# A change to a kernel

A Trainium2 kernel in raw Bass. Each change is traced through the code before it is run; then its result is given, and at the end why.

## The inputs

From the reference program:

~~~python
kernel_name = 'mk_seq_preln_d1_jaxref_r8_221f88'
~~~

The reference program's inputs, by name, type and shape:

~~~text
L0_attn_x: float32 [4, 1024, 128]
L0_attn_dn_g: float32 [128]
L0_attn_dn_b: float32 [128]
L0_attn_gates_w: float32 [128, 384]
L0_attn_gates_b: float32 [384]
L0_attn_lr_w: float32 [128, 1]
L0_attn_lr_b: float32 [1]
L0_attn_out_w: float32 [128, 128]
L0_attn_out_b: float32 [128]
L0_attn_mn_g: float32 [128]
L0_attn_mn_b: float32 [128]
L0_attn_w1: float32 [128, 128]
L0_attn_b1: float32 [128]
L0_attn_w2: float32 [128, 128]
L0_attn_b2: float32 [128]
L0_ffn_gate_w: float32 [8, 128]
L0_ffn_expert_w: float32 [8, 128, 128]
~~~

## The kernel

This version passes the check below. Parts that the changes do not touch are left out, as marked.

~~~python
from contextlib import ExitStack
import concourse.bass as bass
from concourse import mybir
P = 128
Q = 32
EPS = 1e-5
ALU = mybir.AluOpType
ACT = mybir.ActivationFunctionType
AX_X = mybir.AxisListType.X
AX_XY = mybir.AxisListType.XY
F32 = mybir.dt.float32
I32 = mybir.dt.int32
def delta_block_kernel(
    nc: bass.Bass,
    x: bass.AP, dn_g: bass.AP, dn_b: bass.AP, gates_w: bass.AP, gates_b: bass.AP,
    lr_w: bass.AP, lr_b: bass.AP, out_w: bass.AP, out_b: bass.AP,
    mn_g: bass.AP, mn_b: bass.AP, w1: bass.AP, b1: bass.AP, w2: bass.AP, b2: bass.AP,
    gate_w: bass.AP, expert_w: bass.AP,
    out: bass.AP,
):
    NS, L, C = x.shape
    E, F, _ = expert_w.shape
    T = L // P
    NB = P // Q
    TN = T * NS
    NG = 2
    TG = T // NG
    GN = TG * NS
    VW = C + 1
    EH = E // 2
    KW = Q // 2
    assert C == P and F == P and NS == 4 and TN == Q and E == 8 and GN == KW
    PARTS = ((0, 1), (1, 2), (2, 3), (3, 4), (4, 6), (6, 8))
    PART = [j for j, (lo, hi) in enumerate(PARTS) for _ in range(lo, hi)]
    ALL, LOW, HIGH = (0, 1, 2, 3), (0, 1), (2, 3)
    XH_POOL = [()] + [LOW] * (TG - 1) + [(0, 1, 2)] * TG
    XH_ACT = [LOW] + [(2,)] * (TG - 1) + [()] * TG
    XH_DVE = [HIGH] + [(3,)] * (T - 1)
    x_v = x.rearrange("n (t p) c -> p t n c", p=P)
    out_v = out.rearrange("n (t p) c -> p t n c", p=P)
    with ExitStack() as ctx:
        def sb(name, shape, dtype=F32):
            return ctx.enter_context(nc.sbuf_tensor(name, shape, dtype))
        def sem(name):
            return ctx.enter_context(nc.semaphore(name))
        ps = ctx.enter_context(nc.psum_tensor("ps", [P, 8, 512], F32))
        def tiles(bank):
            return ps[:, bank, :].rearrange("p (n c) -> p n c", n=NS)
        def rows(t):
            return t.rearrange("p n c -> p (n c)")
        ident = sb("ident", [P, P])
        cent = sb("cent", [P, P])
        epsc, onec = sb("epsc", [P, 1]), sb("onec", [P, 1])
        oner = sb("oner", [1, P])
        pm = sb("pm", [P, 2])
        wall, gall = sb("wall", [P, 3 * C + 1]), sb("gall", [P, 3 * C + 1])
        ball = sb("ball", [1, 3 * C + 1])
        bob = sb("bob", [P, C])
        bmean = sb("bmean", [P, P])
        wvc, wqT = sb("wvc", [P, VW]), sb("wqT", [P, C])
        wo, w1s, w2s, b2s = sb("wo", [P, C]), sb("w1s", [P, C]), sb("w2s", [P, C]), sb("b2s", [P, C])
        cols = sb("cols", [P, 8])
        dng, dnb, bkc, mng, mnb, b1c, dgb, kb = [cols[:, j:j + 1] for j in range(8)]
        vec = sb("vec", [1, 6, P])
        gw = sb("gw", [E, C])
        gwT = sb("gwT", [P, E])
        ew = sb("ew", [P, E, C])
        ewT, ewC = sb("ewT", [P, E, F]), sb("ewC", [P, E * F + E])
        COLS = (slice(0, 2 * F), slice(2 * F, 5 * F + E), slice(5 * F + E, 8 * F + E))
        x_all = sb("x_all", [P, T, NS, C])
        h_all = sb("h_all", [P, T, NS, C])
        xnT_all = sb("xnT_all", [P, T, NS, P])
        kT_all = sb("kT_all", [P, T, NS, P])
        k_all = sb("k_all", [P, T, NS, C])
        v_all = sb("v_all", [P, T, NS, VW])
        gg_all = sb("gg_all", [P, T, NS, P])
        tt_all = sb("tt_all", [P, T, NS, P])
        da_all = sb("da_all", [2 * Q, T, NS, 2 * Q])
        st = sb("st", [P, 3, T, NS, 6])
        mv = sb("mv", [P, 3, T, NS, 2])
        ab, sd = sb("ab", [P, T, 2, NS]), sb("sd", [P, T, 2, NS])
        rr, nb = sb("rr", [P, T, 2, NS]), sb("nb", [P, T, 2, NS])
        sd2, rr2 = sb("sd2", [P, 2, T, NS]), sb("rr2", [P, 2, T, NS])
        nb2 = sb("nb2", [P, T, NS])
        gd = [sb(f"gd{g}", [P, GN, Q]) for g in range(NG)]
        lt, lts = sb("lt", [P, Q, Q]), sb("lts", [P, Q, Q])
        xi = [sb(f"xi{g}", [P, Q, KW]) for g in range(NG)]
# ... lines 88 to 102 left out
        hid = [k_all[:, 4], k_all[:, 5]]
        x1T = [kT_all[:, 0], kT_all[:, 1]]
        sel = [kT_all[:, 2], kT_all[:, 3]]
        mx = [sb(f"mx{s}", [P, NS]) for s in range(2)]
# ... lines 107 to 130 left out
        odd_sent, zero_sent, two_sent, rest_sent = [[sem(f"{name}_sent{g}") for g in range(NG)]
                                                    for name in ("odd", "zero", "two", "rest")]
        wq_mm, wq_ready, gate_mm, gate_ready = sem("wq_mm"), sem("wq_ready"), sem("gate_mm"), sem("gate_ready")
        ewT_mm, ewT_ready, ewC_mm, ewC_ready = sem("ewT_mm"), sem("ewT_ready"), sem("ewC_mm"), sem("ewC_ready")
        tt_act = sem("tt_act")
        ya_mm, yb_mm, za_mm, zb_mm, y64_mm, t12_mm = (sem("ya_mm"), sem("yb_mm"), sem("za_mm"), sem("zb_mm"),
# ... lines 137 to 142 left out
        h_dve, h_pool, xb2_ready = sem("h_dve"), sem("h_pool"), sem("xb2_ready")
        lrw_last, mm_ready, mw_mm, gn_mm = sem("lrw_last"), sem("mm_ready"), sem("mw_mm"), sem("gn_mm")
        mw_ready, gn_ready = [[sem(f"{name}_ready{pair}") for pair in range(2)] for name in ("mw", "gn")]
        dl_mm, h2_ready, xb_ready = sem("dl_mm"), sem("h2_ready"), sem("xb_ready")
        hst_done, hmv_done, hsd_done, hrr_done, hnb_done = (sem("hst_done"), sem("hmv_done"), sem("hsd_done"),
                                                            sem("hrr_done"), sem("hnb_done"))
        tn_ready, tT_mm, tT_ready = sem("tn_ready"), sem("tT_mm"), sem("tT_ready")
        hid_mm, hid_ready, out_mm, x1_ready = sem("hid_mm"), sem("hid_ready"), sem("out_mm"), sem("x1_ready")
        x1T_mm, x1T_ready, max_done, mask_ready = (sem("x1T_mm"), sem("x1T_ready"), sem("max_done"),
                                                   sem("mask_ready"))
        xst_done, xmv_done, xsd_done, xrr_done = sem("xst_done"), sem("xmv_done"), sem("xsd_done"), sem("xrr_done")
        ex_mm, picked, default_set, scaled, added, last_added, stored = (
            sem("ex_mm"), sem("picked"), sem("default_set"), sem("scaled"), sem("added"), sem("last_added"), sem("stored"))
        def parts(j):
            m, w = Q - 1 - j, j // 2 + 1
            top = m if m * w < Q else (m + 1) // 2
            return [(half, lo, hi) for half, lo, hi in ((0, j + 1, j + 1 + top), (1, j + 1 + top, Q)) if hi > lo]
        ELIM = 4 + sum(2 * len(parts(j)) for j in range(Q - 1))
        def expert(e):
            if e < 2:
                return ps[:, 3, :].rearrange("p (n c) -> p n c", n=2)[:, :, e * F:e * F + F]
            if e < 5:
                return ps[:, 4:6, E + (e - 2) * F:E + (e - 1) * F]
            return ps[:, 6:8, (e - 5) * F:(e - 4) * F]
        block = ctx.enter_context(nc.Block())
        def earlier(eng, semaphore, value):
            if value > 0:
                eng.wait_ge(semaphore, value)
        def joined(eng, pair, t):
            if t > TG:
                eng.wait_ge(pair[1], t - TG)
            elif t > 0:
                eng.wait_ge(pair[0], t)
        def diagonal(t):
            return t[:, :, :].rearrange("p a b -> p (a b)")[:, 0:Q * Q:Q + 1]
        def span(of):
            return slice(of[0], of[-1] + 1)
        def upto(t, of):
            return NS * t + of[-1] + 1
        def by_block(t, g, r, b, lo=0, hi=TG):
            return t[r, TG * g + lo:TG * g + hi, :, Q * b:Q * b + Q].rearrange("p t n c -> p (t n) c")
        def both(n):
            return ps[:, 4 + n // 2, 2 * C * (n % 2):2 * C * (n % 2) + 2 * C]
        @block.sync
        def _(sp):
# ... lines 188 to 190 left out
            for t in range(1, T):
                sp.dma_start(x_all[:, t], x_v[:, t]).then_inc(x_loaded[t], 16)
                if t < 3:
                    e = slice(E - EH * t, E - EH * (t - 1))
                    sp.dma_start(ew[:, e, :], ew_v[:, e, :]).then_inc(ew_loaded[t - 1], 16)
            for dst, src in ((wall[:, 0:C], gates_w[:, 0:C]), (wall[:, 2 * C:3 * C], gates_w[:, 2 * C:3 * C]),
                             (wall[:, 3 * C:3 * C + 1], lr_w), (ball[:, 0:3 * C], gates_b.unsqueeze(0)),
                             (ball[:, 3 * C:3 * C + 1], lr_b.unsqueeze(0))):
                sp.dma_start(dst, src).then_inc(v_loaded, 16)
            sp.dma_start(gw[:, :], gate_w).then_inc(e_loaded, 16)
            for dst, src in ((wo[:, :], out_w), (w1s[:, :], w1), (w2s[:, :], w2), (bob[:, :], out_b.partition_broadcast(P)),
                             (b2s[:, :], b2.partition_broadcast(P)), (vec[:, 3], mn_g.unsqueeze(0)),
                             (vec[:, 4], mn_b.unsqueeze(0)), (vec[:, 5], b1.unsqueeze(0))):
                sp.dma_start(dst, src).then_inc(w_loaded, 16)
            for t in range(T):
                if t == TG - 1:
                    continue
                sp.wait_ge(g_ready, t + 1)
                for b in LOW if t == TG - 2 else range(NB):
                    r = slice(Q * b, Q * b + Q)
                    sp.dma_start(gd[t // TG][r, t % TG * NS:t % TG * NS + NS, :],
                                 gg_all[r, t, :, Q * b:Q * b + Q]).then_inc(gd_sent[t // TG], 16)
            sp.wait_ge(tt_clear, 2)
            for g in range(NG):
                def turned(b, lo):
                    r = slice(Q * b, Q * b + Q)
                    return by_block(tt_all, g, r, b, lo), dT_all[g][r, lo * NS:GN]
                def plain(b, lo):
                    r = slice(Q * b, Q * b + Q)
                    return by_block(da_all, g, r, b, lo), d_all[g][r, lo * NS:GN]
                sp.wait_ge(d_done, g + 1)
                dst, src = plain(1, 0)
                sp.dma_start(dst, src).then_inc(rest_sent[g], 16)
                sp.wait_ge(dT_done, g + 1)
                for (dst, src), sent in ((turned(2, 0), two_sent), (turned(1, 1), odd_sent), (turned(3, 1), odd_sent),
                                         (turned(0, 0), rest_sent), (plain(0, 1), zero_sent)):
                    sp.dma_start(dst, src).then_inc(sent[g], 16)
            for t in range(T - 1):
                sp.wait_ge(added, t + 1)
# ... lines 230 to 236 left out
        def _(pool):
# ... lines 238 to 268 left out
            def xb2_(t):
                pool.wait_ge(h_pool, t + 1)
                pool.wait_ge(h_dve, t + 1)
                nc.gpsimd.tensor_tensor(x_all[:, t], x_all[:, t], b2s[:, :].unsqueeze(1).broadcast_to([P, NS, C]),
                                        ALU.add).then_inc(xb2_ready, 1)
            def xb_(t, of=ALL):
                pool.wait_ge(h2_ready, upto(t, of))
                pool.wait_ge(xb2_ready, t + 1)
                nc.gpsimd.tensor_tensor(x_all[:, t, span(of)], x_all[:, t, span(of)], h_all[:, t, span(of)],
                                        ALU.add).then_inc(xb_ready, len(of))
            def add_(t):
                pool.wait_ge(scaled, t + 1)
                n = span(LOW if t == T - 1 else ALL)
                nc.gpsimd.tensor_tensor(x_all[:, t, n], x_all[:, t, n], sel[t % 2][:, n], ALU.add).then_inc(added, 1)
# ... lines 283 to 298 left out
        def _(act):
            for dst, src in ((vec[:, 0], dn_g.unsqueeze(0)), (vec[:, 1], dn_b.unsqueeze(0)),
                             (vec[:, 2], gates_b[C:2 * C].unsqueeze(0))):
                act.dma_start(dst, src).then_inc(g_loaded, 16)
            act.dma_start(wall[:, C:2 * C], gates_w[:, C:2 * C]).then_inc(k_loaded, 16)
            def root(j):
                lo, hi = PARTS[j]
                act.wait_ge(ab_done, j + 1)
                nc.scalar.activation(sd[:, lo:hi, 1], ab[:, lo:hi, 1], ACT.Sqrt).then_inc(sd_done, 1)
            def xh_(t):
                act.wait_ge(nb_done, PART[t] + 1)
                for n in XH_ACT[t]:
                    nc.scalar.activation(xh[:, t, n], x_all[:, t, n], ACT.Identity, bias=nb[:, t, 1, n:n + 1],
                                         scale=rr[:, t, 1, n:n + 1]).then_inc(xh_act, 1)
            def xnT_(t):
                act.wait_ge(xT_mm, t + 1)
                nc.scalar.activation(rows(xnT_all[:, t]), ps[:, 0, :], ACT.Identity, bias=onec[:, 0:1]).then_inc(xnT_ready, 1)
            def kT_(t):
                act.wait_ge(kT_mm, t + 1)
                nc.scalar.activation(rows(kT_all[:, t]), ps[:, 1, :], ACT.Identity, bias=kb).then_inc(kT_ready, 1)
            def k_(t):
                act.wait_ge(k_mm, t + 1)
                nc.scalar.copy(rows(k_all[:, t]), ps[:, 4 + t // TG, :]).then_inc(k_ready, 1)
            def last_blocks():
                t = TG - 1
                act.wait_ge(g_mm, t + 1)
                for b in (2, 3):
                    r = slice(Q * b, Q * b + Q)
                    last = nc.scalar.copy(gd[0][r, t * NS:GN, :], tiles(2 + t % 2)[r, :, Q * b:Q * b + Q])
                last.then_inc(gd_act, 1)
            def gg_(t):
                act.wait_ge(g_mm, t + 1)
                if t == TG - 1:
                    act.wait_ge(gd_copied, 1)
                nc.scalar.copy(rows(gg_all[:, t]), ps[:, 2 + t % 2, :]).then_inc(g_ready, 1)
                if t == TG - 2:
                    act.wait_ge(g_ready, t + 1)
                    r = slice(3 * Q, 4 * Q)
                    nc.scalar.copy(gd[0][r, t * NS:t * NS + NS, :], gg_all[r, t, :, 3 * Q:4 * Q]).then_inc(gd_act, 1)
            def v_(t):
                b = 4 if t == T - 1 else 2 * (t % 2)
                act.wait_ge(v_mm, t + 1)
                nc.scalar.copy(v_all[:, t].rearrange("p (b n) c -> p b (n c)", b=2), ps[:, b:b + 2, 0:2 * VW]).then_inc(v_ready, 1)
            def nkl_(g):
                act.wait_ge(lt_done, g + 1)
                nc.scalar.activation(nkl[g][:], diagonal(lt), ACT.Sqrt).then_inc(nkl_done, 1)
# ... lines 345 to 354 left out
            for t in range(T):
# ... lines 356 to 370 left out
                if t == TG - 1:
                    last_blocks()
                else:
                    gg_(t)
                if t == 0:
                    root(3)
                if t == TG:
                    nkl_(0)
                if t == TG + 1:
                    act.wait_ge(wv_mm, 1)
                    nc.scalar.copy(wvc[:], ps[:, 5, 32:32 + VW]).then_inc(wv_ready, 1)
            def ewT_(q):
                act.wait_ge(ewT_mm, q + 1)
                nc.scalar.copy(ewT[:, EH * q:EH * q + EH, :].rearrange("p e f -> p (e f)"), ps[:, 6 + q, :]).then_inc(ewT_ready, 1)
            def wq_():
                act.wait_ge(wq_mm, 1)
                nc.scalar.copy(gwT[:], ps[:, 5, 320:320 + E])
                nc.scalar.copy(wqT[:], ps[:, 5, 192:192 + C]).then_inc(wq_ready, 1)
                nc.scalar.copy(cols[:, 3:6], ps[:, 5, 16:19]).then_inc(last_cols, 1)
            def gate_():
                act.wait_ge(gate_mm, 1)
                nc.scalar.copy(ewC[:, 2 * F:2 * F + E], ps[:, 5, 328:328 + E]).then_inc(gate_ready, 1)
            def ewC_(q):
                act.wait_ge(ewC_mm, q + 1)
                if q == 0:
                    nc.scalar.copy(ewC[:, 0:2 * F], ps[:, 6, 0:2 * F])
                    last = nc.scalar.copy(ewC[:, 2 * F + E:4 * F + E], ps[:, 6, 2 * F:4 * F])
                else:
                    last = nc.scalar.copy(ewC[:, 4 * F + E:8 * F + E], ps[:, 7, :])
                last.then_inc(ewC_ready, 1)
            def plain_place(g):
                act.wait_ge(d_done, g + 1)
                nc.scalar.copy(by_block(da_all, g, slice(0, Q), 0, 0, 1), d_all[g][0:Q, 0:NS]).then_inc(tt_act, 1)
            def odd_place(g):
                act.wait_ge(dT_done, g + 1)
                act.wait_ge(tt_clear, 2)
                for b in (1, 3):
                    r = slice(Q * b, Q * b + Q)
                    last = nc.scalar.copy(by_block(tt_all, g, r, b, 0, 1), dT_all[g][r, 0:NS])
                last.then_inc(tt_act, 1)
            def ya(t):
                act.wait_ge(ya_mm, t + 1)
                nc.scalar.copy(yT[t % 2][0:Q].rearrange("p n c -> p (n c)"), ps[0:Q, 6, 0:NS * Q]).then_inc(ya_ready, 1)
            def yb(t):
                act.wait_ge(yb_mm, t + 1)
                nc.scalar.copy(yT[t % 2][2 * Q:3 * Q].rearrange("p n c -> p (n c)"),
                               ps[2 * Q:3 * Q, 7, 0:NS * Q]).then_inc(yb_ready[0], 1)
            def za(t):
                act.wait_ge(za_mm, t + 1)
                nc.scalar.mul(tt_all[0:Q, t, :, Q:2 * Q], ps[0:Q, 6, NS * Q:2 * NS * Q].rearrange("p (n c) -> p n c", n=NS), -1.0)
                nc.scalar.mul(da_all[Q:2 * Q, t, :, 0:Q],
                              ps[Q:2 * Q, 6, 2 * NS * Q:3 * NS * Q].rearrange("p (n c) -> p n c", n=NS), -1.0).then_inc(za_ready, 1)
            def zb(t):
                act.wait_ge(zb_mm, t + 1)
                nc.scalar.mul(tt_all[2 * Q:3 * Q, t, :, 3 * Q:4 * Q],
                              ps[2 * Q:3 * Q, 7, NS * Q:2 * NS * Q].rearrange("p (n c) -> p n c", n=NS),
                              -1.0).then_inc(zb_ready[0], 1)
            def y64_(t):
                act.wait_ge(y64_mm, t + 1)
                nc.scalar.copy(rows(y64[t % 2][:, :, :]), ps[0:2 * Q, 7, 0:2 * NS * Q]).then_inc(y64_ready, 1)
            def t12(t):
                act.wait_ge(t12_mm, t + 1)
                nc.scalar.mul(tt_all[0:2 * Q, t, :, 2 * Q:4 * Q],
                              ps[0:2 * Q, 7, 2 * NS * Q:4 * NS * Q].rearrange("p (n c) -> p n c", n=NS),
                              -1.0).then_inc(t12_ready[0], 1)
            def rv0(n):
                act.wait_ge(nk_done, 1)
                act.wait_ge(v_ready, 1)
                nc.scalar.mul(rv[:, n], v_all[:, 0, n, 0:C], nk[0][:, n:n + 1]).then_inc(rv_ready, 1)
# ... lines 440 to 470 left out
            def w_(t, n):
                act.wait_ge(w_mm, t * NS + n + 1)
                nc.scalar.copy(ww[t % 2][:, n, 0:C], ps[:, n, C:2 * C]).then_inc(w_ready, 1)
            def lrw(t, n):
                act.wait_ge(w_ready, t * NS + n + 1)
                nc.scalar.mul(ww[t % 2][:, n, C:2 * C], ww[t % 2][:, n, 0:C], v_all[:, t, n, C:VW]).then_inc(lrw_ready, 1)
            def s_(t, pair):
                act.wait_ge(s_mm, 2 * t + pair + 1)
                nc.scalar.copy(sm[:, 2 * pair:2 * pair + 2],
                               ps[:, 4 + pair, :].rearrange("p (n c) -> p n c", n=2)[:, :, 0:C]).then_inc(s_ready, 1)
# ... lines 481 to 512 left out
            for t in range(TG - 1, T - 1):
# ... lines 514 to 525 left out
                if t == TG - 1:
# ... lines 527 to 531 left out
                    nc.scalar.activation(sd[:, :, 0], ab[:, :, 0], ACT.Sqrt).then_inc(first_sd, 1)
                else:
                    za(t + 1)
                    s_(t, 0)
# ... lines 536 to 541 left out
            for pair, of in enumerate((LOW, HIGH)):
                act.wait_ge(m_mm, pair + 1)
                nc.scalar.copy(mm[:, span(of)], ps[:, 4 + pair, :].rearrange("p (n c) -> p n c", n=2)[:, :, C:2 * C]
                               ).then_inc(mm_ready, 1)
            act.wait_ge(mw_mm, 1)
            nc.scalar.copy(mw[:, 0:2], tiles(6)[:, 0:2]).then_inc(mw_ready[0], 1)
            def hroot(t, of=ALL):
                act.wait_ge(hmv_done, upto(t, of))
                nc.scalar.activation(sd2[:, 0, t, span(of)], mv[:, 1, t, span(of), 1], ACT.Sqrt,
                                     bias=epsc[:, 0:1]).then_inc(hsd_done, len(of))
            def xroot(t):
                act.wait_ge(xmv_done, t + 1)
                nc.scalar.activation(sd2[:, 1, t], mv[:, 2, t, :, 1], ACT.Sqrt, bias=epsc[:, 0:1]).then_inc(xsd_done, 1)
            def tn_(t, of):
                act.wait_ge(hnb_done, upto(t, of))
                earlier(act, tT_mm, NS * (t - 1))
                for n in of:
                    nc.scalar.activation(tn[t % 2][:, n], h_all[:, t, n], ACT.Identity, bias=nb2[:, t, n:n + 1],
                                         scale=rr2[:, 0, t, n:n + 1]).then_inc(tn_ready, 1)
            def tT_(t, of=ALL, bank=1):
                act.wait_ge(tT_mm, upto(t, of))
                earlier(act, hid_mm, NS * (t - 1))
                nc.scalar.activation(rows(tT[t % 2][:, span(of)]), rows(tiles(bank)[:, span(of)]), ACT.Identity, bias=mnb,
                                     scale=mng).then_inc(tT_ready, len(of))
            def hid_(t, of=ALL, bank=2):
                act.wait_ge(hid_mm, upto(t, of))
                earlier(act, out_mm, NS * (t - 1))
                nc.scalar.activation(rows(hid[t % 2][:, span(of)]), rows(tiles(bank)[:, span(of)]), ACT.Relu,
                                     bias=b1c).then_inc(hid_ready, len(of))
            def x1T_(t, of=ALL, bank=1):
                act.wait_ge(x1T_mm, upto(t, of))
                nc.scalar.copy(rows(x1T[t % 2][:, span(of)]), rows(tiles(bank)[:, span(of)])).then_inc(x1T_ready, len(of))
            def default(t, pair):
                i = 2 * t + pair
                act.wait_ge(ex_mm, 3 * i + 1)
                earlier(act, added, t - 1)
                nc.scalar.copy(sel[t % 2][:, 2 * pair:2 * pair + 2], expert(0)).then_inc(default_set, 1)
            def scale(t, of=ALL):
                act.wait_ge(picked, (E - 1) * (2 * t + of[-1] // 2 + 1))
                act.wait_ge(xrr_done, t + 1)
                for n in of:
                    last = nc.scalar.mul(sel[t % 2][:, n], sel[t % 2][:, n], rr2[:, 1, t, n:n + 1])
                last.then_inc(scaled, 1)
            hroot(0, LOW)
            tn_(0, LOW)
            hroot(0, HIGH)
            act.wait_ge(last_cols, 1)
            tT_(0, LOW)
            tn_(0, HIGH)
            hid_(0, LOW)
            tT_(0, HIGH, 6)
            hroot(1)
            hid_(0, HIGH, 7)
# ... lines 595 to 619 left out
        def _(dve):
# ... lines 621 to 627 left out
            def stats(t):
                dve.wait_ge(x_loaded[t], 16)
                for n in range(NS):
                    if t == 0 and n == 2:
                        dve.wait_ge(x_half, 16)
                    last = nc.vector.bn_stats(st[:, 0, t, n], x_all[:, t, n])
                last.then_inc(stats_done, 1)
            def aggr(j):
                lo, hi = PARTS[j]
                dve.wait_ge(stats_done, hi)
                for t in range(lo, hi):
                    for n in range(NS):
                        last = nc.vector.bn_aggr(mv[:, 0, t, n], st[:, 0, t, n])
                last.then_inc(mv_done, 1)
                dve.wait_ge(mv_done, j + 1)
                nc.vector.tensor_scalar(ab[:, lo:hi, 1], mv[:, 0, lo:hi, :, 1], 1.0 + EPS, EPS * EPS, ALU.mult,
                                        ALU.add).then_inc(ab_done, 1)
            def scales(j):
                lo, hi = PARTS[j]
                dve.wait_ge(sd_done, j + 1)
                nc.vector.reciprocal(rr[:, lo:hi, 1], sd[:, lo:hi, 1]).then_inc(rr_done, 1)
                if lo < TG:
                    dve.wait_ge(rr_done, j + 1)
                    nc.vector.scalar_tensor_tensor(nb[:, lo:hi, 1], mv[:, 0, lo:hi, :, 0], -1.0, rr[:, lo:hi, 1],
                                                   ALU.mult, ALU.mult).then_inc(nb_done, 1)
            def xh_(t):
                dve.wait_ge(rr_done, PART[t] + 1)
                for n in XH_DVE[t]:
                    nc.vector.tensor_scalar(xh[:, t, n], x_all[:, t, n], mv[:, 0, t, n, 0:1], rr[:, t, 1, n:n + 1],
                                            ALU.subtract, ALU.mult).then_inc(xh_dve, 1)
# ... lines 658 to 703 left out
            def prepare(g):
                if g == 0:
                    dve.wait_ge(gd_sent[0], 16 * (NB * (TG - 2) + len(LOW)))
                    dve.wait_ge(gd_copied, 1)
                    dve.wait_ge(gd_act, 2)
# ... lines 709 to 748 left out
            def plain_(g):
                dve.wait_ge(elim, ELIM * (g + 1))
                nc.vector.transpose(d_all[g][:].rearrange("p t (k q) -> p k q t", q=2),
                                    xi[g][:].rearrange("p r k -> p k r")).then_inc(d_done, 1)
            def turned(g):
                dve.wait_ge(d_done, g + 1)
                nc.vector.transpose(dT_all[g][:].rearrange("p t r -> p (t r)"),
                                    d_all[g][:].rearrange("p t r -> p (t r)")).then_inc(dT_done, 1)
            def norms(g):
                dve.wait_ge(nkl_done, g + 1)
                nc.vector.transpose(nk[g][:], nkl[g][:]).then_inc(nk_done, 1)
            def yb(t):
                dve.wait_ge(yb_mm, t + 1)
                nc.vector.tensor_copy(yT[t % 2][2 * Q:3 * Q].rearrange("p n c -> p (n c)"),
                                      ps[2 * Q:3 * Q, 7, 0:NS * Q]).then_inc(yb_ready[1], 1)
            def zb(t):
                dve.wait_ge(zb_mm, t + 1)
                nc.vector.tensor_scalar(tt_all[2 * Q:3 * Q, t, :, 3 * Q:4 * Q],
                                        ps[2 * Q:3 * Q, 7, NS * Q:2 * NS * Q].rearrange("p (n c) -> p n c", n=NS), -1.0, None,
                                        ALU.mult).then_inc(zb_ready[1], 1)
            def t12(t):
                dve.wait_ge(t12_mm, t + 1)
                nc.vector.tensor_scalar(tt_all[0:2 * Q, t, :, 2 * Q:4 * Q],
                                        ps[0:2 * Q, 7, 2 * NS * Q:4 * NS * Q].rearrange("p (n c) -> p n c", n=NS), -1.0, None,
                                        ALU.mult).then_inc(t12_ready[1], 1)
            def rv_(t, n):
                at = t % TG * NS + n
                dve.wait_ge(ks_mm, (t - 1) * NS + n + 1)
                nc.vector.scalar_tensor_tensor(rv[:, n], v_all[:, t, n, 0:C], nk[t // TG][:, at:at + 1], ps[:, n, 0:C],
                                               ALU.mult, ALU.subtract).then_inc(rv_ready, 1)
            def h_(t):
                for n in HIGH:
                    last = nc.vector.tensor_scalar(h_all[:, t, n], x_all[:, t, n], mv[:, 0, t, n, 0:1], rr[:, t, 0, n:n + 1],
                                                   ALU.subtract, ALU.mult)
                last.then_inc(h_dve, 1)
            def rv_all(t):
                for n in range(NS):
                    rv_(t, n)
# ... lines 787 to 841 left out
            def h2_(t, of=ALL, bank=0):
                dve.wait_ge(dl_mm, upto(t, of))
                dve.wait_ge(h_pool, t + 1)
                dve.wait_ge(h_dve, t + 1)
                nc.vector.tensor_tensor(h_all[:, t, span(of)], tiles(bank)[:, span(of)], h_all[:, t, span(of)],
                                        ALU.add).then_inc(h2_ready, len(of))
            def hstats(t, of=ALL):
                dve.wait_ge(h2_ready, upto(t, of))
                for n in of:
                    last = nc.vector.bn_stats(st[:, 1, t, n], h_all[:, t, n])
                last.then_inc(hst_done, len(of))
            def haggr(t, of=ALL):
                dve.wait_ge(hst_done, upto(t, of))
                for n in of:
                    last = nc.vector.bn_aggr(mv[:, 1, t, n], st[:, 1, t, n])
                last.then_inc(hmv_done, len(of))
            def hscale(t, of=ALL):
                dve.wait_ge(hsd_done, upto(t, of))
                nc.vector.reciprocal(rr2[:, 0, t, span(of)], sd2[:, 0, t, span(of)]).then_inc(hrr_done, len(of))
            def hbias(t, of=ALL):
                dve.wait_ge(hrr_done, upto(t, of))
                nc.vector.scalar_tensor_tensor(nb2[:, t, span(of)], mv[:, 1, t, span(of), 0], -1.0, rr2[:, 0, t, span(of)],
                                               ALU.mult, ALU.mult).then_inc(hnb_done, len(of))
            def x1_(t, of=ALL, bank=2):
                dve.wait_ge(out_mm, upto(t, of))
                dve.wait_ge(xb_ready, upto(t, of))
                nc.vector.tensor_tensor(x_all[:, t, span(of)], tiles(bank)[:, span(of)], x_all[:, t, span(of)],
                                        ALU.add).then_inc(x1_ready, len(of))
            def xstats(t, of):
                dve.wait_ge(x1_ready, upto(t, of))
                for n in of:
                    last = nc.vector.bn_stats(st[:, 2, t, n], x_all[:, t, n])
                last.then_inc(xst_done, len(of))
            def xaggr(t):
                dve.wait_ge(xst_done, NS * (t + 1))
                for n in range(NS):
                    last = nc.vector.bn_aggr(mv[:, 2, t, n], st[:, 2, t, n])
                last.then_inc(xmv_done, 1)
            def xscale(t):
                dve.wait_ge(xsd_done, t + 1)
                nc.vector.reciprocal(rr2[:, 1, t], sd2[:, 1, t]).then_inc(xrr_done, 1)
            def choose(t, pair):
                i = 2 * t + pair
                of = slice(2 * pair, 2 * pair + 2)
                scores = ps[:, 4:6, 0:E]
                dve.wait_ge(ex_mm, 3 * i + 2)
                nc.vector.tensor_reduce(mx[t % 2][:, of], scores, AX_X, ALU.max).then_inc(max_done, 1)
                dve.wait_ge(max_done, i + 1)
                nc.vector.tensor_tensor(mask[t % 2][:, of], scores, mx[t % 2][:, of].unsqueeze(2).broadcast_to([P, 2, E]),
                                        ALU.is_equal).then_inc(mask_ready, 1)
            def pick(t, pair, j):
                e, i = j + 1, 2 * t + pair
                n = slice(2 * pair, 2 * pair + 2)
                if j == 0:
                    dve.wait_ge(mask_ready, i + 1)
                    dve.wait_ge(default_set, i + 1)
                else:
                    dve.wait_ge(picked, (E - 1) * i + j)
                if e == 5:
                    dve.wait_ge(ex_mm, 3 * i + 3)
                nc.vector.copy_predicated(
                    sel[t % 2][:, n], mask[t % 2][:, n, E - 1 - e].unsqueeze(2).broadcast_to([P, 2, F]),
                    expert(e)).then_inc(picked, 1)
            h2_(0, LOW)
            hstats(0, LOW)
            haggr(0, LOW)
            h2_(0, HIGH, 3)
            hscale(0, LOW)
            hbias(0, LOW)
            hstats(0, HIGH)
            haggr(0, HIGH)
            h2_(1, ALL, 4)
            hscale(0, HIGH)
            hbias(0, HIGH)
            h2_(2, ALL, 5)
            hstats(1)
            haggr(1)
            h2_(3)
# ... lines 920 to 968 left out
            dve.wait_ge(xrr_done, T)
            dve.wait_ge(picked, 2 * (E - 1) * T)
            for n in HIGH:
                last = nc.vector.scalar_tensor_tensor(x_all[:, t, n], sel[t % 2][:, n], rr2[:, 1, t, n:n + 1], x_all[:, t, n],
                                                      ALU.mult, ALU.add)
            last.then_inc(last_added, 1)
        @block.tensor
        def _(pe):
            def turn(bank, src, ready, of=ALL, by=1):
                for n in of:
                    last = nc.tensor.transpose(tiles(bank)[:, n], src(n), ident[:])
                last.then_inc(ready, by)
            def four(bank, lhsT, rhs, ready, of=ALL, by=1):
                for n in of:
                    last = nc.tensor.matmul(tiles(bank)[:, n], lhsT(n), rhs(n), start=True, stop=True)
                last.then_inc(ready, by)
            def xT_(t):
                for of, done in ((XH_ACT, xh_act), (XH_DVE, xh_dve), (XH_POOL, xh_pool)):
                    earlier(pe, done, sum(len(of[i]) for i in range(t + 1)))
                earlier(pe, xnT_ready, t)
                turn(0, lambda n: xh[:, t, n], xT_mm)
            def kT_(t):
                pe.wait_ge(xnT_ready, t + 1)
                earlier(pe, kT_ready, t)
                nc.tensor.matmul(ps[:, 1, :], gall[:, C:2 * C], rows(xnT_all[:, t]), start=True, stop=True).then_inc(kT_mm, 1)
            def k_(t):
                pe.wait_ge(kT_ready, t + 1)
                earlier(pe, k_ready, t)
                turn(4 + t // TG, lambda n: kT_all[:, t, n], k_mm)
            def gram(t):
                pe.wait_ge(kT_ready, t + 1)
                earlier(pe, g_ready, t - 1)
                four(2 + t % 2, lambda n: kT_all[:, t, n], lambda n: kT_all[:, t, n], g_mm)
            def v_(t, of=ALL):
                b = 4 if t == T - 1 else 2 * (t % 2)
                earlier(pe, v_ready, t - 1)
                for n in of:
                    last = nc.tensor.matmul(ps[:, b + n // 2, VW * (n % 2):VW * (n % 2) + VW], xnT_all[:, t, n], wvc[:],
                                            start=True, stop=True)
                if NS - 1 in of:
                    last.then_inc(v_mm, 1)
            def folded(dst, of, ready):
                nc.tensor.matmul(dst, cent[:], gall[:, of], start=True, stop=False)
                nc.tensor.matmul(dst, bmean[:], wall[:, of], start=False, stop=False)
                nc.tensor.matmul(dst, oner[:], ball[:, of], start=False, stop=True).then_inc(ready, 1)
            def unread(count):
                for _ in range(count):
                    nc.tensor.matmul(ps[:, 7, 0:P], ident[:], ident[:], start=True, stop=True)
            def columns(lo, at, ready):
                for j in range(3):
                    last = nc.tensor.matmul(ps[:, 5, at + j:at + j + 1], vec[:, lo + j], onec[0:1, 0:1], start=True, stop=True)
                last.then_inc(ready, 1)
            def ewT_(q):
                pe.wait_ge(ew_loaded[q], 16)
                turn(6 + q, lambda n: ew[:, E - 1 - (EH * q + n)], ewT_mm)
            def wq_():
                pe.wait_ge(e_loaded, 16)
                dst = ps[:, 5, 192:192 + C]
                nc.tensor.matmul(dst, gall[:, 0:C], cent[:], start=True, stop=False)
                nc.tensor.matmul(dst, wall[:, 0:C], bmean[:], start=False, stop=False)
                nc.tensor.matmul(dst, ball[:, 0:C], oner[:], start=False, stop=True)
                nc.tensor.transpose(ps[:, 5, 320:320 + E], gw[:], ident[0:E, 0:E])
                pe.wait_ge(w_loaded, 16 * 8)
                columns(3, 16, wq_mm)
            def gate_():
                pe.wait_ge(wq_ready, 1)
                pe.wait_ge(last_cols, 1)
                nc.tensor.matmul(ps[:, 5, 328:328 + E], cent[:], gwT[:], start=True, stop=True).then_inc(gate_mm, 1)
            def ewC_(q):
                pe.wait_ge(ewT_ready, q + 1)
                nc.tensor.matmul(ps[:, 6 + q, :], cent[:], ewT[:, EH * q:EH * q + EH, :].rearrange("p e f -> p (e f)"),
                                 start=True, stop=False)
                nc.tensor.matmul(ps[:, 6 + q, :], cent[:], ident[:, :].unsqueeze(1).broadcast_to([P, EH, F]),
                                 start=False, stop=True).then_inc(ewC_mm, 1)
            def ya(t):
                if t % TG == 0:
                    pe.wait_ge(tt_act, 2 * (t // TG) + 2)
                else:
                    pe.wait_ge(odd_sent[t // TG], 16 * 2)
                earlier(pe, za_ready, t)
                joined(pe, zb_ready, t)
                for n in range(NS):
                    for bank, lo, ready in ((6, 0, ya_mm), (7, 2 * Q, yb_mm)):
                        hi = lo + Q
                        last = nc.tensor.matmul(ps[lo:lo + Q, bank, n * Q:n * Q + Q], gg_all[hi:hi + Q, t, n, lo:lo + Q],
                                                tt_all[hi:hi + Q, t, n, hi:hi + Q], start=True, stop=True)
                        if n == NS - 1:
                            last.then_inc(ready, 1)
            def za(t):
                s = t % 2
                if t % TG == 0:
                    pe.wait_ge(tt_act, 2 * (t // TG) + 2)
                else:
                    pe.wait_ge(zero_sent[t // TG], 16)
                pe.wait_ge(ya_ready, t + 1)
                joined(pe, yb_ready, t + 1)
                for n in range(NS):
                    lower = nc.tensor.matmul(ps[2 * Q:3 * Q, 7, (NS + n) * Q:(NS + n + 1) * Q],
                                             d_all[t // TG][2 * Q:3 * Q, t % TG * NS + n], yT[s][2 * Q:3 * Q, n],
                                             start=True, stop=True)
                    if n == NS - 1:
                        lower.then_inc(zb_mm, 1)
                    nc.tensor.matmul(ps[0:Q, 6, (NS + n) * Q:(NS + n + 1) * Q], da_all[0:Q, t, n, 0:Q], yT[s][0:Q, n],
                                     start=True, stop=True)
                    upper = nc.tensor.matmul(ps[Q:2 * Q, 6, (2 * NS + n) * Q:(2 * NS + n + 1) * Q], yT[s][0:Q, n],
# ... lines 1074 to 1076 left out
            def y64_(t):
                joined(pe, zb_ready, t + 1)
                joined(pe, t12_ready, t)
                pe.wait_ge(two_sent[t // TG], 16)
                for n in range(NS):
                    last = nc.tensor.matmul(ps[0:2 * Q, 7, 2 * n * Q:2 * (n + 1) * Q], gg_all[2 * Q:4 * Q, t, n, 0:2 * Q],
                                            tt_all[2 * Q:4 * Q, t, n, 2 * Q:4 * Q], start=True, stop=True)
                last.then_inc(y64_mm, 1)
            def t12(t):
                pe.wait_ge(y64_ready, t + 1)
                pe.wait_ge(za_ready, t + 1)
                pe.wait_ge(da_clear, 1)
                pe.wait_ge(rest_sent[t // TG], 16 * 2)
                for n in range(NS):
                    last = nc.tensor.matmul(ps[0:2 * Q, 7, 2 * (NS + n) * Q:2 * (NS + n + 1) * Q], da_all[:, t, n],
                                            y64[t % 2][:, n], start=True, stop=True)
                last.then_inc(t12_mm, 1)
# ... lines 1094 to 1101 left out
            pe.wait_ge(k_loaded, 16)
            nc.tensor.matmul(ps[:, 5, 0:1], wall[:, C:2 * C], dgb, start=True, stop=True).then_inc(kb_mm, 1)
            ewT_(0)
            pe.wait_ge(scaled_k, 1)
# ... lines 1106 to 1127 left out
            ewC_(0)
            pe.wait_ge(gate_ready, 1)
            k_(4)
            v_(2)
# ... lines 1132 to 1137 left out
            v_(5)
            pe.wait_ge(ewC_ready, 2)
            ya(0)
            v_(6, LOW)
# ... lines 1142 to 1150 left out
            def ks(t, n):
                pe.wait_ge(s_ready, 2 * (t - 1) + n // 2 + 1)
                nc.tensor.matmul(ps[:, n, 0:C], kT_all[:, t, n], sm[:, n], start=True, stop=True).then_inc(ks_mm, 1)
            def w_(t, n):
                pe.wait_ge(rv_ready, t * NS + n + 1)
                if n == 0:
                    joined(pe, t12_ready, t + 1)
                nc.tensor.matmul(ps[:, n, C:2 * C], tt_all[:, t, n], rv[:, n], start=True, stop=True).then_inc(w_mm, 1)
            def s_(t, n, of=slice(0, 2 * C)):
                if of.stop == C:
                    pe.wait_ge(w_ready, t * NS + n + 1)
# ... lines 1162 to 1171 left out
            FIRST, SECOND = slice(0, C), slice(C, 2 * C)
# ... lines 1173 to 1180 left out
            for t in range(1, T):
# ... lines 1182 to 1196 left out
                if t + 1 == TG:
                    ya(t + 1)
                else:
                    za(t + 1)
                for n in LOW:
                    s_(t, n)
                if t + 1 == TG:
                    za(t + 1)
                else:
                    y64_(t + 1)
                for n in HIGH:
                    s_(t, n)
                if t + 1 == TG:
                    y64_(t + 1)
                else:
                    t12(t + 1)
            for n in range(NS):
                s_(T - 1, n, SECOND)
            pe.wait_ge(w_loaded, 16 * 8)
            for pair, of in enumerate((LOW, HIGH)):
                pe.wait_ge(mm_ready, pair + 1)
                four((6, 1)[pair], lambda n: mm[:, n], lambda n: wqT[:], mw_mm, of)
            for pair, (bank, of) in enumerate(((7, LOW), (3, HIGH))):
                pe.wait_ge(mw_ready[pair], 1)
                four(bank, lambda n: mw[:, n], lambda n: wo[:], gn_mm, of)
            def delta(t, of=ALL, bank=0):
                earlier(pe, h2_ready, (0, 0, 0, 2, 4, 8, 16, 28)[t])
                four(bank, lambda n: xnT_all[:, t, n], lambda n: gn[:, n], dl_mm, of, len(of))
            def tT_(t, of=ALL, bank=1):
                pe.wait_ge(tn_ready, upto(t, of))
                earlier(pe, x1T_ready, NS * t)
                turn(bank, lambda n: tn[t % 2][:, n], tT_mm, of, len(of))
            def hid_(t, of=ALL, bank=2):
                pe.wait_ge(tT_ready, upto(t, of))
                earlier(pe, x1_ready, NS * t)
                nc.tensor.matmul(rows(tiles(bank)[:, span(of)]), w1s[:], rows(tT[t % 2][:, span(of)]), start=True,
                                 stop=True).then_inc(hid_mm, len(of))
            def out_(t, of=ALL, bank=2):
                pe.wait_ge(hid_ready, upto(t, of))
                four(bank, lambda n: hid[t % 2][:, n], lambda n: w2s[:], out_mm, of, len(of))
            def x1T_(t, of=ALL, bank=1):
                pe.wait_ge(x1_ready, upto(t, of))
                pe.wait_ge(tT_ready, upto(t, of))
                turn(bank, lambda n: x_all[:, t, n], x1T_mm, of, len(of))
            def experts(t, pair, third):
                i = 2 * t + pair
                pe.wait_ge(x1T_ready, NS * t + 2 * pair + 2)
                earlier(pe, picked, (E - 1) * (i - 1) + (1, 4, 7)[third])
                of = COLS[third]
                w = of.stop - of.start
                for n in range(2):
                    dst = ps[:, 3, n * w:n * w + w] if third == 0 else ps[:, 2 + 2 * third + n, 0:w]
                    last = nc.tensor.matmul(dst, x1T[t % 2][:, 2 * pair + n], ewC[:, of], start=True, stop=True)
                last.then_inc(ex_mm, 1)
            pe.wait_ge(gn_ready[0], 1)
            delta(0, LOW)
            pe.wait_ge(gn_ready[1], 1)
            delta(0, HIGH, 3)
            delta(1, ALL, 4)
            delta(2, ALL, 5)
            delta(3)
            tT_(0, LOW)
            delta(4, ALL, 3)
            hid_(0, LOW)
            tT_(0, HIGH, 6)
            delta(5, ALL, 4)
            out_(0, LOW)
            hid_(0, HIGH, 7)
            x1T_(0, LOW)
            out_(0, HIGH, 7)
            delta(6)
            x1T_(0, HIGH, 6)
            pe.wait_ge(h2_ready, NS * 5)
            experts(0, 0, 0)
            pe.wait_ge(h2_ready, NS * 6)
            for t in range(T):
                if t + 1 < T:
                    tT_(t + 1)
                if t > 0:
                    experts(t, 0, 0)
                if 0 < t < T - 1:
                    hid_(t + 1)
                experts(t, 0, 1)
                if t == 0:
                    hid_(t + 1)
                if t == 1:
                    delta(T - 1)
                experts(t, 0, 2)
                if t + 1 < T:
                    out_(t + 1)
                experts(t, 1, 0)
                experts(t, 1, 1)
                if t + 1 < T:
                    x1T_(t + 1)
                experts(t, 1, 2)
_INS = ["x", "dn_g", "dn_b", "gates_w", "gates_b", "lr_w", "lr_b", "out_w", "out_b", "mn_g", "mn_b", "w1", "b1", "w2", "b2"]
def kernel(**inputs):
    import numpy as _np
    import concourse.bacc as _bacc
    from concourse import mybir as _mybir
    from concourse.bass_utils import run_bass_kernel_spmd as _run
    nc = _bacc.Bacc("TRN2", target_bir_lowering=False, num_devices=1)
    arrays, args = {}, []
    for name in [f"L0_attn_{n}" for n in _INS] + ["L0_ffn_gate_w", "L0_ffn_expert_w"]:
        a = _np.ascontiguousarray(inputs[name])
        arrays[f"in_{name}_dram"] = a
        args.append(nc.dram_tensor(f"in_{name}_dram", a.shape, _mybir.dt.from_np(a.dtype), kind="ExternalInput").ap())
    shape = inputs["L0_attn_x"].shape
    args.append(nc.dram_tensor("out_dram", shape, _mybir.dt.float32, kind="ExternalOutput").ap())
    delta_block_kernel(nc, *args)
    r = _run(nc, [arrays], core_ids=[0])
    return r.results[0]["out_dram"]
~~~

## The check

Each version is built for the chip and then run in the instruction-level simulator with its race detector on. The run must end, and the outputs must be finite and agree with the reference within bounds. A version can fail by a data race, a semaphore race, a deadlock, NaN or inf, wrong values, a read of memory that it has not written, or a refusal by the build. The simulator fills memory that was never written with NaN and refuses most reads of bytes that still belong to an earlier tile. The race detector takes semaphore waits and drains, with what follows from them, as order. Queue order serves between TensorE's matmuls and transposes, except in the row-tile case below; on another engine it does not order a compute instruction's write after an earlier compute instruction's read, whatever the distance. It also counts as data races, when nothing orders them, two engines on one PSUM bank and 32-partition quadrant, reads included; two matmuls from different row tiles of one tiling mode into one bank and quadrant; and two Pool instructions in which different Q7 cores both read or both write the same 16 partitions, the cores being counted from each operand's start partition. A wait on an engine's compute instruction covers its earlier compute instructions. Most reads of SBUF or PSUM bytes last written under another tensor's name are refused, padding included.

## Change 1, to the kernel above

~~~diff
--- before.py
+++ after.py
@@ -66,7 +66,8 @@
         gwT = sb("gwT", [P, E])
         ew = sb("ew", [P, E, C])
         ewT, ewC = sb("ewT", [P, E, F]), sb("ewC", [P, E * F + E])
-        COLS = (slice(0, 2 * F), slice(2 * F, 5 * F + E), slice(5 * F + E, 8 * F + E))
+        PLACE = (1, 0) + tuple(range(2, E))
+        COLS = [slice(0, E + F)] + [slice(E + e * F, E + min(e + 2, E) * F) for e in range(1, E, 2)]
         x_all = sb("x_all", [P, T, NS, C])
         h_all = sb("h_all", [P, T, NS, C])
         xnT_all = sb("xnT_all", [P, T, NS, P])
@@ -158,12 +159,12 @@
             top = m if m * w < Q else (m + 1) // 2
             return [(half, lo, hi) for half, lo, hi in ((0, j + 1, j + 1 + top), (1, j + 1 + top, Q)) if hi > lo]
         ELIM = 4 + sum(2 * len(parts(j)) for j in range(Q - 1))
+        def part(j):
+            w = COLS[j].stop - COLS[j].start
+            return ps[:, 3 + j, 0:2 * w].rearrange("p (n c) -> p n c", n=2)
         def expert(e):
-            if e < 2:
-                return ps[:, 3, :].rearrange("p (n c) -> p n c", n=2)[:, :, e * F:e * F + F]
-            if e < 5:
-                return ps[:, 4:6, E + (e - 2) * F:E + (e - 1) * F]
-            return ps[:, 6:8, (e - 5) * F:(e - 4) * F]
+            lo = E if PLACE[e] == 0 else (PLACE[e] - 1) % 2 * F
+            return part((PLACE[e] + 1) // 2)[:, :, lo:lo + F]
         block = ctx.enter_context(nc.Block())
         def earlier(eng, semaphore, value):
             if value > 0:
@@ -389,15 +390,11 @@
                 nc.scalar.copy(cols[:, 3:6], ps[:, 5, 16:19]).then_inc(last_cols, 1)
             def gate_():
                 act.wait_ge(gate_mm, 1)
-                nc.scalar.copy(ewC[:, 2 * F:2 * F + E], ps[:, 5, 328:328 + E]).then_inc(gate_ready, 1)
+                nc.scalar.copy(ewC[:, 0:E], ps[:, 5, 328:328 + E]).then_inc(gate_ready, 1)
             def ewC_(q):
                 act.wait_ge(ewC_mm, q + 1)
-                if q == 0:
-                    nc.scalar.copy(ewC[:, 0:2 * F], ps[:, 6, 0:2 * F])
-                    last = nc.scalar.copy(ewC[:, 2 * F + E:4 * F + E], ps[:, 6, 2 * F:4 * F])
-                else:
-                    last = nc.scalar.copy(ewC[:, 4 * F + E:8 * F + E], ps[:, 7, :])
-                last.then_inc(ewC_ready, 1)
+                lo = E + EH * F * q
+                nc.scalar.copy(ewC[:, lo:lo + EH * F], ps[:, 6 + q, :]).then_inc(ewC_ready, 1)
             def plain_place(g):
                 act.wait_ge(d_done, g + 1)
                 nc.scalar.copy(by_block(da_all, g, slice(0, Q), 0, 0, 1), d_all[g][0:Q, 0:NS]).then_inc(tt_act, 1)
@@ -573,7 +570,7 @@
                 nc.scalar.copy(rows(x1T[t % 2][:, span(of)]), rows(tiles(bank)[:, span(of)])).then_inc(x1T_ready, len(of))
             def default(t, pair):
                 i = 2 * t + pair
-                act.wait_ge(ex_mm, 3 * i + 1)
+                act.wait_ge(ex_mm, len(COLS) * i + 2)
                 earlier(act, added, t - 1)
                 nc.scalar.copy(sel[t % 2][:, 2 * pair:2 * pair + 2], expert(0)).then_inc(default_set, 1)
             def scale(t, of=ALL):
@@ -883,8 +880,8 @@
             def choose(t, pair):
                 i = 2 * t + pair
                 of = slice(2 * pair, 2 * pair + 2)
-                scores = ps[:, 4:6, 0:E]
-                dve.wait_ge(ex_mm, 3 * i + 2)
+                scores = part(0)[:, :, 0:E]
+                dve.wait_ge(ex_mm, len(COLS) * i + 1)
                 nc.vector.tensor_reduce(mx[t % 2][:, of], scores, AX_X, ALU.max).then_inc(max_done, 1)
                 dve.wait_ge(max_done, i + 1)
                 nc.vector.tensor_tensor(mask[t % 2][:, of], scores, mx[t % 2][:, of].unsqueeze(2).broadcast_to([P, 2, E]),
@@ -897,8 +894,7 @@
                     dve.wait_ge(default_set, i + 1)
                 else:
                     dve.wait_ge(picked, (E - 1) * i + j)
-                if e == 5:
-                    dve.wait_ge(ex_mm, 3 * i + 3)
+                dve.wait_ge(ex_mm, len(COLS) * i + (PLACE[e] + 1) // 2 + 1)
                 nc.vector.copy_predicated(
                     sel[t % 2][:, n], mask[t % 2][:, n, E - 1 - e].unsqueeze(2).broadcast_to([P, 2, F]),
                     expert(e)).then_inc(picked, 1)
@@ -1020,7 +1016,7 @@
                 last.then_inc(ready, 1)
             def ewT_(q):
                 pe.wait_ge(ew_loaded[q], 16)
-                turn(6 + q, lambda n: ew[:, E - 1 - (EH * q + n)], ewT_mm)
+                turn(6 + q, lambda n: ew[:, E - 1 - PLACE[EH * q + n]], ewT_mm)
             def wq_():
                 pe.wait_ge(e_loaded, 16)
                 dst = ps[:, 5, 192:192 + C]
@@ -1238,16 +1234,14 @@
                 pe.wait_ge(x1_ready, upto(t, of))
                 pe.wait_ge(tT_ready, upto(t, of))
                 turn(bank, lambda n: x_all[:, t, n], x1T_mm, of, len(of))
-            def experts(t, pair, third):
+            def experts(t, pair, *which):
                 i = 2 * t + pair
                 pe.wait_ge(x1T_ready, NS * t + 2 * pair + 2)
-                earlier(pe, picked, (E - 1) * (i - 1) + (1, 4, 7)[third])
-                of = COLS[third]
-                w = of.stop - of.start
-                for n in range(2):
-                    dst = ps[:, 3, n * w:n * w + w] if third == 0 else ps[:, 2 + 2 * third + n, 0:w]
-                    last = nc.tensor.matmul(dst, x1T[t % 2][:, 2 * pair + n], ewC[:, of], start=True, stop=True)
-                last.then_inc(ex_mm, 1)
+                for j in which:
+                    earlier(pe, picked, (E - 1) * (i - 1) + min(max(1, 2 * j), E - 1))
+                    for n in range(2):
+                        last = nc.tensor.matmul(part(j)[:, n], x1T[t % 2][:, 2 * pair + n], ewC[:, COLS[j]], start=True, stop=True)
+                    last.then_inc(ex_mm, 1)
             pe.wait_ge(gn_ready[0], 1)
             delta(0, LOW)
             pe.wait_ge(gn_ready[1], 1)
@@ -1269,26 +1263,26 @@
             pe.wait_ge(h2_ready, NS * 5)
             experts(0, 0, 0)
             pe.wait_ge(h2_ready, NS * 6)
+            experts(0, 0, 1)
             for t in range(T):
                 if t + 1 < T:
                     tT_(t + 1)
                 if t > 0:
-                    experts(t, 0, 0)
+                    experts(t, 0, 0, 1)
                 if 0 < t < T - 1:
                     hid_(t + 1)
-                experts(t, 0, 1)
+                experts(t, 0, 2)
                 if t == 0:
                     hid_(t + 1)
                 if t == 1:
                     delta(T - 1)
-                experts(t, 0, 2)
+                experts(t, 0, 3, 4)
                 if t + 1 < T:
                     out_(t + 1)
-                experts(t, 1, 0)
-                experts(t, 1, 1)
+                experts(t, 1, 0, 1, 2)
                 if t + 1 < T:
                     x1T_(t + 1)
-                experts(t, 1, 2)
+                experts(t, 1, 3, 4)
 _INS = ["x", "dn_g", "dn_b", "gates_w", "gates_b", "lr_w", "lr_b", "out_w", "out_b", "mn_g", "mn_b", "w1", "b1", "w2", "b2"]
 def kernel(**inputs):
     import numpy as _np
~~~

### Trace

1. The hunks in order.
 - `PLACE`, `COLS`: five column ranges of `ewC` replace three.
 - `part(j)`, `expert(e)`: new PSUM map, part j in bank 3+j.
 - `gate_`, `ewC_`: gate weights move to `ewC[:, 0:E]`; one copy per half.
 - `default`: threshold `len(COLS) * i + 2` on `ex_mm`.
 - `choose`: scores from `part(0)`, threshold `+ 1`.
 - `pick`: an `ex_mm` wait on every pick.
 - `ewT_`: source expert permuted by `PLACE`.
 - `experts(t, pair, *which)`: loop over parts, new `picked` thresholds.
 - The final PE loop: new calls, one of them before the loop.

2. Shapes. With E=8 and F=128, `COLS` is 0:136, 136:392, 392:648, 648:904, 904:1032. The last stop uses `min(9, 8)`, giving 8+1024=1032, exactly the width of `ewC` (`E * F + E`). The widths are 136, 256, 256, 256, 128, so `part(j)` uses 272, 512, 512, 512, 256 fp32 columns. All fit one 2 KiB bank, the limit the Trainium skill's PSUM page gives for a matmul output. Banks are 3, 4, 5, 6, 7. The name `part` does not collide with `parts` or `PART` in the printed lines.

3. Does each expert land where `expert(e)` looks? Column position p holds `ew[E - 1 - PLACE[p]]`. `PLACE` swaps 0 and 1 and is its own inverse, so expert e sits at p=`PLACE[e]` and is `ew[7 - e]`, as before.
 - e=0: p=1, part 1, lo=0; column 136 is E+F. Agrees.
 - e=1: p=0, part 0, lo=8. Agrees.
 - e=2: p=2, part 1, lo=128; column 264 is E+2F. Agrees.
 - e=5: p=5, part 3, lo=0; column 648 is E+5F. Agrees.
 - e=7: p=7, part 4, lo=0; column 904. Agrees.
 For q=0 the transposes read ew 6, 7, 5, 4, all inside the slice 4:8 that `ew_loaded[0]` covers; q=1 reads 3..0. The values stay matched to the mask column `E - 1 - e`, since the gate columns keep their order.

4. Who writes `ewC` before use? `gate_` writes 0:8, `ewC_(0)` writes 8:520, `ewC_(1)` writes 520:1032. Together they cover the tensor without overlap. Each `ewC_` still increments `ewC_ready` once, and PE passes `pe.wait_ge(gate_ready, 1)` and `pe.wait_ge(ewC_ready, 2)` long before `experts`. Dropping one of the two copies for q=0 removes no increment. The copies are ScalarE reads of a PSUM bank into SBUF, legal.

5. `ex_mm` values. Part j of item i=2t+pair brings the count to 5i+j+1. PE issues parts in ascending order: (0,0) has part 0, part 1, then 2, then 3 and 4; (0,1) has 0,1,2 then 3,4; t=1..7 has 0,1 then 2 then 3,4. The last item, i=15, ends at 80.
 - `choose` waits 5i+1: part 0. Right.
 - `default` waits 5i+2: part 1, where expert 0 lies. Right.
 - `pick` waits 5i + part + 1: e=1 gives +1, e=2 gives +2, e=3 and 4 give +3, e=5 and 6 give +4, e=7 gives +5. All match.
 One engine increments, so no threshold can be met by a different increment.

6. Can PE overwrite a bank still being read? Part j of item i waits `picked` ≥ 7(i-1) + (1, 2, 4, 6, 7)[j].
 - Bank 3: readers are `choose` and pick 1; count 1 covers both, as pick 1 waits `mask_ready`.
 - Bank 4: readers are ACT's `default` and pick 2. Pick 1 waits `default_set`, pick 2 waits `picked` from pick 1, so count 2 covers ACT as well. ACT and DVE never read bank 4 together for the same reason; `default(i+1)` waits for part 1 of i+1, itself after pick 2 of i.
 - Bank 5: picks 3, 4; count 4. Bank 6: picks 5, 6; count 6. Bank 7: pick 7; count 7.
 At i=0 every threshold is ≤ 0 and skipped; at i=1 they are 1, 2, 4, 6, 7; at i=15 they are 99, 100, 102, 104, 105. These banks are private to one item at a time, so the ordering holds.

7. First use of each bank at i=0, where nothing waits on `picked`.
 - Bank 3: last held `delta(4, ALL, 3)`; PE waits `h2_ready` 20 before part 0.
 - Bank 4: held `delta(5, ALL, 4)`; `experts(0, 0, 1)` stands after the wait for 24.
 - Bank 5: held `delta(2)`; its reader is within the first 12.
 - Bank 6: held `x1T_(0, HIGH, 6)`, read by ACT. `experts(0, 0, 3, 4)` itself waits only `x1T_ready` 2, which does not cover the HIGH half. But `tT_(1)` came earlier with `earlier(pe, x1T_ready, NS * t)`, value 4. Closed by that line.
 - Bank 7: held `out_(0, HIGH, 7)`, read by DVE's `x1_`; `x1T_(0, HIGH, 6)` waited `x1_ready` 4.
 The h2 bank arguments of items 4 and 5 lie in left-out lines, but those delta banks are untouched by the diff.

8. Two start=True matmuls share a bank per part. The second clears `has_written` bits but, as the skill's PSUM page states, not data; each group is a single complete matmul with disjoint columns. All operands span 128 partitions, so no differing row tiles arise.

9. SBUF reuse. `choose` now starts earlier: does it overwrite `mask[t % 2][:, of]` under a pick of item i-4? Part 0 waits for 7(i-1)+1 picks, beyond 7(i-3), so those reads are done, and the order reaches DVE through `ex_mm`. `mx` of i-4 was consumed before that `mask_ready`. `x1T[t % 2]`: `x1T_(t + 1)` on PE follows all experts of t-1, which used the same buffer, and ACT writes after `x1T_mm`. `sel` keeps `earlier(act, added, t - 1)`.

10. Deadlock. At these points in the PE stream the finished experts include at least the old set: before the loop gate,0,1,2 against 0,1; then 0 to 4; then all. The sole tightening is for t>0: part 1, with expert 0, and therefore `hid_(t+1)`, needs pick 2 of item i-1 rather than pick 1. Could pick 2 need something behind `hid_(t+1)`? `out_(t+1)` already followed all seven picks of i-1. Pick 2 itself needs only pick 1 and part 1 of i-1, issued earlier. Only a DVE instruction placed between those two picks that awaits ACT work queued after `hid_` or `default(t, 0)` could close a cycle; the DVE and ACT final loops are left out, so this cannot be settled from print. The `choose` wait got weaker, and the parts that the extra `pick` waits name wait themselves for no pick later than those of item i-1. At t=1, `delta(T - 1)` keeps its place after the wait for pick 4.

11. New operands: `part(0)[:, :, 0:E]` is one PSUM input for `tensor_reduce`; in the `is_equal` it meets an SBUF operand. `copy_predicated` takes an SBUF mask and PSUM data of [P, 2, F] as before. Strides 136 and 256 are fp32-aligned.

12. Weighing. Every index, count and bank traced agrees. The riskiest new access is ACT's read of expert 0 in bank 4, which PE and DVE also use; it is closed by `dve.wait_ge(default_set, i + 1)` followed by the `picked` chain. The remaining doubt is the hidden DVE and ACT order of step 10. The forecast is a pass.

Verdict before the run: it passes the check (chance of passing: 88 in 100).

### Result

The version passed the check.

## Why change 1 passed

A near version failed with a data race:

~~~text
PsumBankConflict: PSUM bank conflict (core 0): PE WRITE(ps) and the earlier DVE READ(ps) both use PSUM bank 4, partitions 0-31, and nothing orders them: the earlier instruction is DVE instruction #447 and engine PE is only synchronized with DVE instructions through #446.
Prior Instruction I-1749 : DVE TensorTensor out=[dt.float32@h_all_set+2560:[[4096, 128], [1, 512]]] in=[dt.float32@ps_set+2048:[[4096, 128], [1, 512]], dt.float32@h_all_set+2560:[[4096, 128], [1, 512]]] op=AluOpType.add  update:S[h2_ready]+=4
[cut]
~~~

From that version to this one:

~~~diff
--- before.py
+++ after.py
@@ -67,4 +67,5 @@
         ew = sb("ew", [P, E, C])
         ewT, ewC = sb("ewT", [P, E, F]), sb("ewC", [P, E * F + E])
+        PLACE = (1, 0) + tuple(range(2, E))
         COLS = [slice(0, E + F)] + [slice(E + e * F, E + min(e + 2, E) * F) for e in range(1, E, 2)]
         x_all = sb("x_all", [P, T, NS, C])
@@ -163,6 +164,6 @@
             return ps[:, 3 + j, 0:2 * w].rearrange("p (n c) -> p n c", n=2)
         def expert(e):
-            lo = E if e == 0 else (e - 1) % 2 * F
-            return part((e + 1) // 2)[:, :, lo:lo + F]
+            lo = E if PLACE[e] == 0 else (PLACE[e] - 1) % 2 * F
+            return part((PLACE[e] + 1) // 2)[:, :, lo:lo + F]
         block = ctx.enter_context(nc.Block())
         def earlier(eng, semaphore, value):
@@ -570,5 +571,5 @@
             def default(t, pair):
                 i = 2 * t + pair
-                act.wait_ge(ex_mm, len(COLS) * i + 1)
+                act.wait_ge(ex_mm, len(COLS) * i + 2)
                 earlier(act, added, t - 1)
                 nc.scalar.copy(sel[t % 2][:, 2 * pair:2 * pair + 2], expert(0)).then_inc(default_set, 1)
@@ -894,5 +895,5 @@
                 else:
                     dve.wait_ge(picked, (E - 1) * i + j)
-                dve.wait_ge(ex_mm, len(COLS) * i + (e + 1) // 2 + 1)
+                dve.wait_ge(ex_mm, len(COLS) * i + (PLACE[e] + 1) // 2 + 1)
                 nc.vector.copy_predicated(
                     sel[t % 2][:, n], mask[t % 2][:, n, E - 1 - e].unsqueeze(2).broadcast_to([P, 2, F]),
@@ -1016,5 +1017,5 @@
             def ewT_(q):
                 pe.wait_ge(ew_loaded[q], 16)
-                turn(6 + q, lambda n: ew[:, E - 1 - (EH * q + n)], ewT_mm)
+                turn(6 + q, lambda n: ew[:, E - 1 - PLACE[EH * q + n]], ewT_mm)
             def wq_():
                 pe.wait_ge(e_loaded, 16)
@@ -1261,6 +1262,7 @@
             x1T_(0, HIGH, 6)
             pe.wait_ge(h2_ready, NS * 5)
-            experts(0, 0, 0, 1)
+            experts(0, 0, 0)
             pe.wait_ge(h2_ready, NS * 6)
+            experts(0, 0, 1)
             for t in range(T):
                 if t + 1 < T:
~~~

The new map puts part j in bank 3+j, so `experts(0, 0, 1)` is the first expert matmul into bank 4. That bank last held `delta(5, ALL, 4)`, and VectorE still has to read it for item 5's add. No `picked` wait helps here: at i=0 the threshold is 7·(-1)+2 = -5, which `earlier` skips. `x1T_ready` says nothing of item 5 either.

What orders the write is `pe.wait_ge(h2_ready, NS * 6)`. The increments of `h2_ready` are 4 per item, so 24 means that items 0 to 5 have been added. Part 0 needs only 20, because bank 3 held `delta(4, ALL, 3)`.

The near version issued `experts(0, 0, 0, 1)` directly after the wait for 20. Its message fits exactly: `ps_set+2048` is 4·512, bank 4; `h_all_set+2560` is 5·512, item 5; the update is `S[h2_ready]+=4`. PE was ordered only through VectorE instruction #446, and the read is #447. The passing version splits the call, with part 1 after the wait for 24. The other lines of the diff move expert 0 from bank 3 to bank 4, and the message does not speak of them. In the near version ScalarE's `default` and VectorE's `choose` both waited only for part 0 and both read bank 3, and no printed line ordered the two reads; the `PLACE` lines take that away.

The deciding rule comes from the message and the Trainium skill's PSUM page: two engines on one bank and quadrant must be ordered, reads included. In the earlier kernel the first expert matmul into bank 4 also stood after the wait for 24.

On a chip. No chip run of this version is shown, and a pass in the simulator leaves that open.

The trace in hindsight. The forecast was right. Step 7 decided it: "`experts(0, 0, 1)` stands after the wait for 24", which is the line the near version lacked. It took the reader of item 5's bank from left-out lines; the message now shows it as bank 4.

Step 10 has one false claim, "The sole tightening is for t>0". `default(0, 0)` tightened too: its wait went from `ex_mm` 1 to 2, and the second increment comes after PE's wait for `h2_ready` 24, where the first needed 20. The step left the hidden ACT and DVE order open; the pass settles in the simulator that no cycle closes there. The remaining counts hold on recount: 80 for the last `ex_mm`, 99 to 105 for the last `picked` thresholds.

To carry over. When a change spreads matmul outputs over other PSUM banks, check for each bank's first new write which engine last read the old contents, and that a wait before that write counts that read; waits kept for later rounds may be skipped at i=0.
